# A change to a kernel

A Trainium2 kernel in raw Bass. Each change is traced through the code before it is run; then its result is given, and at the end why.

## The kernel

This version passes the check below. Parts that the changes do not touch are left out, as marked.

~~~python
from contextlib import ExitStack
import concourse.bass as bass
from concourse import mybir
F32 = mybir.dt.float32
F32R = mybir.dt.float32r
ALU = mybir.AluOpType
ACT = mybir.ActivationFunctionType
P = 128
BATCH, SEQ, DM = 4, 2048, 512
DI, DS, KC = 1024, 16, 4
EPS = 1e-5
NB = DM // P
ND = DI // P
PAD_L, PAD_R = 1, 2
FT = 512
FJ = FT // P
FC = SEQ // FT
NX = FC
T = 256
TJ = T // P
TH = T + PAD_L + PAD_R
MC = SEQ // T
SG = 4
NG = DS // SG
NU = NG * ND
NH = 4
NM = 2
NL = 4
ROW = SEQ + PAD_L + PAD_R
TAIL = T + TH
def ffn_phase(nc, name, x_in, w_r, w_k, w_v, mu_r, mu_k, out, hT_pad=None):
    mixer = hT_pad is not None
    x_v = x_in.rearrange("b (c j p) d -> (b c) p j d", c=FC, p=P)
    out_v = out.rearrange("b (c j p) d -> (b c) p j d", c=FC, p=P)
    with ExitStack() as ctx:
        def sb(n, shape, dt=F32):
            return ctx.enter_context(nc.sbuf_tensor(f"{name}_{n}", shape, dt))
        def sem(n):
            return ctx.enter_context(nc.semaphore(f"{name}_{n}"))
# ... lines 40 to 42 left out
        mu = sb("mu", [P, 2, NB])
        half = sb("half", [P, FJ])
        x = sb("x", [P, NX, FJ, DM])
        stats = sb("stats", [P, FJ, 6])
# ... lines 47 to 66 left out
        ps_kr = [ctx.enter_context(nc.psum_tensor(f"{name}_ps_kr{n}", [P, 512], F32)) for n in range(2)]
        ps_v = [ctx.enter_context(nc.psum_tensor(f"{name}_ps_v{n}", [P, 512], F32)) for n in range(2)]
        ps_t = [ctx.enter_context(nc.psum_tensor(f"{name}_ps_t{n}", [P, 512], F32)) for n in range(2)]
# ... lines 70 to 104 left out
        def over_chunks(eng, prologue, body):
            if prologue:
                prologue()
            with eng.Fori(0, BATCH - 1) as b:
                for c in range(FC):
                    body(b, c, FC * b + c, 0)
            for c in range(FC):
                body(BATCH - 1, c, FC * (BATCH - 1) + c, FC - c)
        def norms_before_2(i, left):
            return 2 * i + 3 - {1: 2, 2: 1}.get(left, 0)
        @block.sync
        def _(sp):
# ... lines 117 to 131 left out
            def body(b, c, i, left):
                sp.wait_ge(s_xs if mixer else s_x1, i + 1)
                sp.dma_start(out_v[i], x[:, c]).then_inc(s_out, 16)
                if left == 0:
                    sp.wait_ge(s_out, 16 * (i + 1))
                    sp.dma_start(x[:, c], x_v[i + NX]).then_inc(s_x[c], 16)
                if mixer:
                    sp.wait_ge(s_t2c, NB * (i + 1))
                    sp.dma_start(hT_pad[:, :, bass.ds(ROW * b + PAD_L + c * FT, FT)], h2T[:, :, 0:FT]).then_inc(s_ht, 16)
# ... lines 141 to 145 left out
        def _(pool):
            nc.gpsimd.memset(ident[:, :], 0.0).then_inc(s_id, 1)
            nc.gpsimd.memset(half[:, :], -0.5).then_inc(s_id, 1)
            pool.wait_ge(s_id, 2)
            nc.gpsimd.affine_select(out=ident[:, :], in_=ident[:, :], compare_op=ALU.not_equal, fill=1.0,
# ... lines 151 to 153 left out
            def power(which, k):
                pool.wait_ge(s_ve, k + 1)
                nc.gpsimd.tensor_tensor(rstd[:, which], ve[:, which], half[:, :], ALU.pow).then_inc(s_rs, 1)
            def shift(i, slot):
                pool.wait_ge(s_tc, NB * (i + 1))
                pool.wait_ge(s_prev, i + 1)
                if not (isinstance(i, int) and i == 0):
                    pool.wait_ge(s_xr, i)
                nc.gpsimd.tensor_tensor(dsh[:, :, :], xhT[:, slot, :, 1:FT + 1], xhT[:, slot, :, 0:FT],
                                        ALU.subtract).then_inc(s_dsh, 1)
            def prologue():
                power(0, 0)
                shift(0, 0)
                power(0, 1)
                shift(1, 1)
                power(0, 2)
            def body(b, c, i, left):
                if left == 0 or left > 2:
                    shift(i + 2, c % 2)
                if mixer:
                    power(1, norms_before_2(i, left))
                    pool.wait_ge(s_h2, FJ * (i + 1))
                    nc.gpsimd.tensor_tensor(x[:, c], x[:, c], h2[:, :, :], ALU.add).then_inc(s_xs, 1)
                if left == 0 or left > 3:
                    power(0, norms_before_2(i, left) + 1 if mixer else i + 3)
            over_chunks(pool, prologue, body)
        @block.scalar
        def _(act):
            def copy_weights():
                for g in range(3 * NB):
                    act.wait_ge(s_wt, g + 1)
                    nc.scalar.activation(w_hi[:, g // NB, g % NB, :], ps_t[g % 2][:, :], ACT.Copy).then_inc(s_wh, 1)
            def copy_xhT(i, slot, seq_start):
                if not (isinstance(i, int) and i < 2):
                    act.wait_ge(s_xr, i - 1)
                if seq_start:
                    nc.scalar.activation(xhT[:, slot, :, 0], ident[:, 0:NB], ACT.Copy, scale=0.0).then_inc(s_prev, 1)
                else:
                    act.wait_ge(s_tc, NB * i)
                    nc.scalar.activation(xhT[:, slot, :, 0], xhT[:, 1 - slot, :, FT], ACT.Copy).then_inc(s_prev, 1)
                for f in range(NB):
                    act.wait_ge(s_t, NB * i + f + 1)
                    nc.scalar.activation(xhT[:, slot, f, 1:FT + 1], ps_t[f % 2][:, :], ACT.Copy).then_inc(s_tc, 1)
            def high_xk(i):
                if not (isinstance(i, int) and i == 0):
                    act.wait_ge(s_kr, 2 * NB * i - NB)
                act.wait_ge(s_mk, NB * (i + 1))
                nc.scalar.activation(xk_hi[:, :, :], mix[:, :, :], ACT.Copy).then_inc(s_hi, 1)
            def high_xr(i):
                if not (isinstance(i, int) and i == 0):
                    act.wait_ge(s_kr, 2 * NB * i)
                act.wait_ge(s_mr, NB * (i + 1))
                nc.scalar.activation(xr_hi[:, :, :], mix[:, :, :], ACT.Copy).then_inc(s_hi, 1)
            def copy_k(i):
                for d in range(NB):
                    act.wait_ge(s_kr, 2 * NB * i + d + 1)
                    nc.scalar.activation(ka[:, d, :], ps_kr[d % 2][:, :], ACT.Relu).then_inc(s_kre, 1)
                    act.wait_ge(s_kre, 2 * NB * i + d + 1)
                    nc.scalar.activation(ka[:, d, :], ka[:, d, :], ACT.Square).then_inc(s_sq, 1)
                    act.wait_ge(s_sq, NB * i + d + 1)
                    nc.scalar.activation(ka_hi[:, d, :], ka[:, d, :], ACT.Copy).then_inc(s_relu, 1)
            def copy_r(i):
                if not (isinstance(i, int) and i == 0):
                    act.wait_ge(s_x1, i)
                for j in range(FJ):
                    act.wait_ge(s_kr, 2 * NB * i + NB + j + 1)
                    nc.scalar.activation(rt[:, j, :], ps_kr[j % 2][:, :], ACT.Tanh, scale=0.5).then_inc(s_kre, 1)
            def prologue():
                act.wait_ge(s_id, 3)
                copy_weights()
                copy_xhT(0, 0, True)
                high_xk(0)
                high_xr(0)
                copy_k(0)
                copy_xhT(1, 1, False)
                high_xk(1)
                copy_r(0)
                high_xr(1)
            def body(b, c, i, left):
                if left == 0 or left > 2:
                    copy_xhT(i + 2, c % 2, c + 2 == FC)
                if left == 0 or left > 1:
                    copy_k(i + 1)
                if mixer:
                    act.wait_ge(s_ht, (2 * BATCH + 1) * 16 + 16 * i)
                    for f in range(NB):
                        act.wait_ge(s_t2, NB * i + f + 1)
                        nc.scalar.activation(h2T[:, f, 0:FT], ps_t[f % 2][:, :], ACT.Copy).then_inc(s_t2c, 1)
                if left == 0 or left > 2:
                    high_xk(i + 2)
                if left == 0 or left > 1:
                    copy_r(i + 1)
                if left == 0 or left > 2:
                    high_xr(i + 2)
            over_chunks(act, prologue, body)
        @block.vector
        def _(dve):
            V = nc.vector
            def norm(which, src, dst, k, done, before):
                st = 2 * FJ * k
                for j in range(FJ):
# ... lines 255 to 266 left out
            def norm1(i, slot, k, nth):
                dve.wait_ge(s_x[slot], 16 * nth)
                def free():
                    if not (isinstance(i, int) and i == 0):
                        dve.wait_ge(s_t, NB * i)
                norm(0, x[:, slot], hx, k, s_hx, free)
# ... lines 273 to 283 left out
            def mixed_k(i, slot):
                mixed(i, slot, 1, xk_lo, xk_hi, s_mk, s_xk)
            def mixed_r(i, slot):
                mixed(i, slot, 0, xr_lo, xr_hi, s_mr, s_xr)
            def split_k(i):
                for d in range(NB):
                    dve.wait_ge(s_relu, NB * i + d + 1)
                    V.tensor_tensor(ka_lo[:, d, :], ka[:, d, :], ka_hi[:, d, :].bitcast(F32),
                                    ALU.subtract).then_inc(s_ka, 1)
# ... lines 293 to 305 left out
            def body(b, c, i, left):
                for j in range(FJ):
                    dve.wait_ge(s_v, FJ * i + j + 1)
                    dve.wait_ge(s_kre, 2 * NB * i + NB + j + 1)
                    V.scalar_tensor_tensor(out=rt[:, j, :], in0=rt[:, j, :], scalar=1.0, in1=ps_v[j % 2][:, :],
                                           op0=ALU.add, op1=ALU.mult).then_inc(s_vt, 1)
                dve.wait_ge(s_vt, FJ * (i + 1))
                for j in range(FJ):
                    ins = V.scalar_tensor_tensor(out=x[:, c, j, :], in0=rt[:, j, :], scalar=0.25,
                                                 in1=x[:, c, j, :], op0=ALU.mult, op1=ALU.add)
                ins.then_inc(s_x1, 1)
                if mixer:
                    dve.wait_ge(s_x1, i + 1)
                    def free():
                        if left in (1, 2):
                            dve.wait_ge(s_t2, NB * i)
                            dve.wait_ge(s_xs, i)
                    norm(1, x[:, c], h2, norms_before_2(i, left), s_h2, free)
                if left == 0 or left > 1:
                    split_k(i + 1)
                if left == 0 or left > 2:
                    mixed_k(i + 2, c % 2)
                if left == 0 or left > 3:
                    nth = (b if c + 3 < FC else b + 1) + 1
                    norm1(i + 3, (c + 3) % NX, norms_before_2(i, left) + 1 if mixer else i + 3, nth)
                if left == 0 or left > 2:
                    mixed_r(i + 2, c % 2)
            over_chunks(dve, None, body)
        @block.tensor
        def _(pe):
            M = nc.tensor
            def turn_weights():
                for g in range(3 * NB):
                    if g >= 2:
                        pe.wait_ge(s_wc, g - 1)
                    for o in range(NB):
                        ins = M.transpose(ps_t[g % 2][:, o * P:(o + 1) * P],
                                          w_nat[g // NB][:, o, (g % NB) * P:(g % NB + 1) * P], ident[:, :])
                    ins.then_inc(s_wt, 1)
            def turn(i, src, ready, done, copied_before):
                pe.wait_ge(ready, FJ * (i + 1))
                for f in range(NB):
                    copied_before(f)
                    for j in range(FJ):
                        ins = M.transpose(ps_t[f % 2][:, j * P:(j + 1) * P], src[:, j, f * P:(f + 1) * P], ident[:, :])
                    ins.then_inc(done, 1)
            def turn1(i):
                def bank(f):
                    if f >= 2:
                        pe.wait_ge(s_tc, NB * i + f - 1)
                    elif mixer and not (isinstance(i, int) and i < 3):
                        pe.wait_ge(s_t2c, NB * (i - 2))
                    elif isinstance(i, int) and i == 0:
                        pe.wait_ge(s_wc, 3 * NB)
                    else:
                        pe.wait_ge(s_tc, NB * i)
                turn(i, hx, s_hx, s_t, bank)
            def turn2(i):
                def bank(f):
                    if f >= 2:
                        pe.wait_ge(s_t2c, NB * i + f - 1)
                    elif isinstance(i, int) and i >= BATCH * FC - 2:
                        pe.wait_ge(s_tc, NB * BATCH * FC)
                        if i == BATCH * FC - 1:
                            pe.wait_ge(s_t2c, NB * i)
                    else:
                        pe.wait_ge(s_tc, NB * (i + 3))
                turn(i, h2, s_h2, s_t2, bank)
            def bank_free(n, first):
                if not (first and n < 2):
                    pe.wait_ge(s_kre, n - 1)
            def split_product(ps, terms):
                last = len(terms) - 1
                for n, (a_hi, a_lo, b_hi, b_lo) in enumerate(terms):
                    M.matmul(ps, a_hi, b_lo, start=(n == 0), stop=False)
                    M.matmul(ps, a_hi, b_hi, start=False, stop=False)
                    ins = M.matmul(ps, a_lo, b_hi, start=False, stop=(n == last))
                return ins
            def k_products(i):
                pe.wait_ge(s_xk, i + 1)
                for d in range(NB):
                    bank_free(2 * NB * i + d, isinstance(i, int) and i == 0 and d < 2)
                    o = slice(d * P, (d + 1) * P)
                    ins = split_product(ps_kr[d % 2][:, :], [
                        (w_hi[:, 1, f, o], w_lo[:, 1, f, o], xk_hi[:, f, :], xk_lo[:, f, :]) for f in range(NB)])
                    ins.then_inc(s_kr, 1)
            def r_products(i):
                pe.wait_ge(s_xr, i + 1)
                for j in range(FJ):
                    bank_free(2 * NB * i + NB + j, False)
                    t = slice(j * P, (j + 1) * P)
                    ins = split_product(ps_kr[j % 2][:, :], [
                        (xr_hi[:, f, t], xr_lo[:, f, t], w_hi[:, 0, f, :], w_lo[:, 0, f, :]) for f in range(NB)])
                    ins.then_inc(s_kr, 1)
            def v_products(i, c):
                pe.wait_ge(s_ka, NB * (i + 1))
                for j in range(FJ):
                    if j >= 2 or not (c == 0):
                        pe.wait_ge(s_vt, FJ * i + (j - 1 if j >= 2 else 0))
                    t = slice(j * P, (j + 1) * P)
                    ins = split_product(ps_v[j % 2][:, :], [
                        (ka_hi[:, d, t], ka_lo[:, d, t], w_hi[:, 2, d, :], w_lo[:, 2, d, :]) for d in range(NB)])
                    ins.then_inc(s_v, 1)
            def prologue():
                pe.wait_ge(s_id, 3)
                pe.wait_ge(s_w, 5 * 16)
                turn_weights()
                turn1(0)
                k_products(0)
                turn1(1)
                r_products(0)
            def body(b, c, i, left):
                if left == 0 or left > 2:
                    turn1(i + 2)
                v_products(i, c)
                if left == 0 or left > 1:
                    k_products(i + 1)
                if mixer:
                    turn2(i)
                if left == 0 or left > 1:
                    r_products(i + 1)
            over_chunks(pe, prologue, body)
def bcast(ap, n):
    return ap.unsqueeze(1).to_broadcast([ap.shape[0], n, ap.shape[1]])
def mixer_phase(nc, hT_pad, xs_in, w_in, conv_w, conv_b, w_x, w_dt, b_dt, w_out, a_mat, d_vec, bc_dram, out):
    xs_v = xs_in.rearrange("b (c j p) d -> (b c) p j d", c=MC, p=P)
    out_v = out.rearrange("b (c j p) d -> (b c) p j d", c=MC, p=P)
    LAST = BATCH * MC - 1
    with ExitStack() as ctx:
        def sb(n, shape):
            return ctx.enter_context(nc.sbuf_tensor(f"mx_{n}", shape, F32))
        def sem(n):
            return ctx.enter_context(nc.semaphore(f"mx_{n}"))
# ... lines 439 to 445 left out
        bdt = sb("bdt", [P, ND])
        a_sb = sb("a", [P, ND, DS])
        d_sb = sb("d", [P, ND])
        hst = sb("hst", [P, ND, DS])
# ... lines 450 to 452 left out
        en = sb("en", [P, 2, T])
        dl = sb("dl", [P, NL, T])
        du = sb("du", [P, 2, T])
        zs = sb("zs", [P, 2, T])
        gy = sb("gy", [P, 2, T])
        bs = sb("bs", [P, NG, SG, T])
        cs = sb("cs", [P, NG, SG, T])
        bc = sb("bc", [2 * DS, T])
        dbu = sb("dbu", [P, NM, SG, T])
        hp = sb("hp", [P, NH, SG, T])
        xo = sb("xo", [P, TJ, DM])
        ps_y = [ctx.enter_context(nc.psum_tensor(f"mx_ps_y{n}", [P, 512], F32)) for n in range(2)]
        ps_da = [ctx.enter_context(nc.psum_tensor(f"mx_ps_da{n}", [P, 2, T], F32)) for n in range(2)]
        ps_o = [ctx.enter_context(nc.psum_tensor(f"mx_ps_o{n}", [P, DM], F32)) for n in range(TJ)]
        ps_m = [ctx.enter_context(nc.psum_tensor(f"mx_ps_m{n}", [P, 512], F32)) for n in range(2)]
        s_id = sem("ident_made")
        s_w = sem("weights_loaded")
        s_mean = sem("w_in_mean")
        s_cen = sem("w_in_centred")
        s_prep = sem("weights_scaled")
        s_ht = [sem(f"hT_loaded{n}") for n in range(2)]
# ... lines 474 to 481 left out
        s_ct = sem("conv_tanh")
        s_u = sem("u_ready")
        s_bc = sem("bc_copied")
        s_bcd = sem("bc_stored")
# ... lines 486 to 491 left out
        s_dl = sem("delta_ready")
        s_du = sem("du_ready")
        s_m1 = sem("dbu_ready")
        s_da = sem("da_ready")
        s_sc = sem("scanned")
        s_m2 = sem("hc_ready")
        s_pr = sem("pairs_added")
# ... lines 499 to 505 left out
        s_o = sem("out_ready")
        s_out = sem("out_stored")
        s_rst = sem("state_zeroed")
        block = ctx.enter_context(nc.Block())
        mean_w = hp[:, 0, 0, 0:P]
        AT = {
            "in": [n - NU for n in (2, 4, 6, 8, 11, 14, 17, 20)],
            "bc": [24 - NU],
            "dt": [NG * b - 2 * NG - 1 for b in range(ND)],
            "gate": [NG * b + 1 for b in range(ND)],
        }
        AT["dt0"] = [n - 1 for n in AT["dt"]]
        DT_EARLY = 4
        YG_AT = [NG * b + NG + 3 for b in range(ND)]
        OUT_AT = [n + 1 for n in YG_AT]
        EVAC_AT = [OUT_AT[-1] + 1]
        TAP, TANH, SILU = 1, 2, 2
        GATE, COPY = 1, 1
        RELU, EXP = 1, 1
        LOG_AT = [AT["dt"][b] + 2 for b in range(1, ND, 2)]
        PAIR_LAG, SUM_LAG = 2, 3
        PAIRED = [n % NG != 0 for n in range(NU)]
        def due(units, n, i, lag=0):
            shifts = (1, 0) if is0(i) else (1, 0, -1)
            return [(b, s) for s in shifts for b, at in enumerate(units) if at + lag == n - NU * s]
        def is0(i):
            return isinstance(i, int) and i == 0
        order = []
        for n in range(NU):
            for kind, units in (("bc", "bc"), ("gate", "gate"), ("in", "in"), ("dt", "dt0")):
                order += [(kind, b, s) for b, s in due(AT[units], n, 0)]
        first_order = [(kind, b) for kind, units in (("in", "in"), ("bc", "bc"), ("dt", "dt0"))
                       for b, at in enumerate(AT[units]) if at < 0]
        def shift(kind, b):
            return 1 if AT[kind][b] < 0 else 0
        def bank(kind, b, c, cp):
            s = shift(kind, b)
            if is0(c) and s:
                return ps_m[first_order.index((kind, b)) % 2]
            return ps_m[(len(first_order) + len(order) * ((cp - s) % 2) + order.index((kind, b, s))) % 2]
        def over_chunks(eng, prologue, body, sequence=None, epilogue=None):
            if prologue:
                prologue()
            if sequence:
                sequence(0)
            body(0, 0)
            body(1, 1)
            with eng.Fori(1, MC // 2) as c2:
                for par in range(2):
                    body(2 * c2 + par, par)
            with eng.Fori(1, BATCH) as b:
                if sequence:
                    sequence(b)
                with eng.Fori(0, MC // 2) as c2:
                    for par in range(2):
                        body(MC * b + 2 * c2 + par, par)
            if epilogue:
                epilogue()
        @block.sync
        def _(sp):
# ... lines 566 to 577 left out
            def load_hT(b, c, par):
                sp.dma_start(hT[:, par], hT_pad[:, :, bass.ds(ROW * b + T * c, TH)]).then_inc(s_ht[par], 16)
            def spread(g, dst, done, first):
                rows = bc_dram[first + SG * g:first + SG * (g + 1), :].rearrange("s t -> (s t)")
                sp.dma_start(dst[:, g].rearrange("p s t -> p (s t)"),
                             rows.unsqueeze(0).to_broadcast([P, SG * T])).then_inc(done[g], 16)
            def store_bc(i):
                sp.wait_ge(s_bc, 16 * (i + 1))
                sp.dma_start(bc_dram[:, :], bc[:, :]).then_inc(s_bcd, 16)
                sp.wait_ge(s_bcd, 16 * (i + 1))
            def chunk(i, par, b_next, c_next):
# ... lines 589 to 592 left out
                for g in range(NG):
                    sp.wait_ge(s_m1, NU * i + NU - NG + g + 1)
                    spread(g, bs, s_bl, 0)
                    sp.wait_ge(s_m2, NU * i + NU - NG + g + 1)
                    spread(g, cs, s_cl, DS)
                    if g == 0:
# ... lines 599 to 608 left out
            def last_pair(b):
                for par in range(2):
                    chunk(MC * b + MC - 2 + par, par, b + 1, par)
# ... lines 612 to 617 left out
            with sp.Fori(1, BATCH) as b:
# ... lines 619 to 621 left out
                last_pair(b)
            sp.wait_ge(s_out, 16 * (LAST + 1))
        @block.gpsimd
        def _(pool):
            G = nc.gpsimd
# ... lines 627 to 631 left out
            def pairs(c, n):
                if PAIRED[n]:
                    k = n % NH
                    pool.wait_ge(s_m2, NU * c + n + 1)
                    G.tensor_tensor(hp[:, k, 0:2, :], hp[:, k, 0:2, :], hp[:, k, 2:4, :], ALU.add).then_inc(s_pr, 1)
            def body(i, par):
                for n in range(NU):
                    b, g = divmod(n, NG)
                    if g == 0:
                        pool.wait_ge(s_dl, ND * i + b + 1)
                        G.tensor_tensor(du[:, b % 2, :], dl[:, b % NL, :], u[:, par, b, :], ALU.mult).then_inc(s_du, 1)
                    if b == 0:
                        pool.wait_ge(s_bl[g], 16 * (i + 1))
                    if g == 0:
                        pool.wait_ge(s_du, ND * i + b + 1)
                    if not (is0(i) and n < NM):
                        pool.wait_ge(s_sc, 2 * NU * i + 2 * (n - NM + 1))
                    G.tensor_tensor(dbu[:, n % NM], bs[:, g], bcast(du[:, b % 2, :], SG), ALU.mult).then_inc(s_m1, 1)
                    if n >= PAIR_LAG:
                        pairs(i, n - PAIR_LAG)
                    elif not is0(i):
                        pairs(i - 1, NU + n - PAIR_LAG)
            over_chunks(pool, None, body, None, lambda: [pairs(LAST, n) for n in range(NU - PAIR_LAG, NU)])
        @block.scalar
        def _(act):
            A = nc.scalar
            def tap0(c, cp, b):
                act.wait_ge(s_pi, ND * c + b + 1)
                A.activation(u[:, cp, b, :], bank("in", b, c, cp)[:, 0:T], ACT.Identity, scale=cw[:, 0, b:b + 1],
                             bias=cb[:, b:b + 1]).then_inc(s_c0, 1)
            def conv_tanh(c, cp, b):
                act.wait_ge(s_cq, ND * c + b + 1)
                A.activation(ct[:, b % 2, :], u[:, cp, b, :], ACT.Tanh).then_inc(s_ct, 1)
            def copy_bc(c, cp):
                act.wait_ge(s_pb, c + 1)
                if not is0(c):
                    act.wait_ge(s_bcd, 16 * c)
                A.activation(bc[:, :], bank("bc", 0, c, cp)[0:2 * DS, 0:T], ACT.Copy).then_inc(s_bc, 16)
            def relu(c, cp, b):
                ps = bank("dt", b, c, cp)[:, 0:T]
                act.wait_ge(s_pd, ND * c + b + 1)
                A.activation(en[:, b % 2, :], ps, ACT.Abs, bias=bdt[:, b:b + 1]).then_inc(s_abs, 1)
                A.activation(dl[:, b % NL, :], ps, ACT.Relu, bias=bdt[:, b:b + 1]).then_inc(s_rl, 1)
            def exp_neg(c, b):
                act.wait_ge(s_abs, ND * c + b + 1)
                A.activation(en[:, b % 2, :], en[:, b % 2, :], ACT.Exp, scale=-1.0).then_inc(s_en, 1)
            def log(c, pair):
                act.wait_ge(s_en, ND * c + 2 * pair + 2)
                A.activation(en[:, :, :], en[:, :, :], ACT.Ln, bias=1.0).then_inc(s_sp, 1)
            def gate_tanh(c, cp, b):
                act.wait_ge(s_pz, ND * c + b + 1)
                if b >= 2 or not is0(c):
                    act.wait_ge(s_g, ND * c + b - 1)
                A.activation(zs[:, b % 2, :], bank("gate", b, c, cp)[:, 0:T], ACT.Tanh, scale=0.5).then_inc(s_zt, 1)
            def prologue():
                act.wait_ge(s_w, 16 * 9)
                act.wait_ge(s_prep, 3)
                for b in range(ND):
                    tap0(0, 0, b)
                    conv_tanh(0, 0, b)
                copy_bc(0, 0)
                A.preload_act_table_set("natural_log_exp_and_others")
                for b in range(2):
                    relu(0, 0, b)
                    exp_neg(0, b)
                log(0, 0)
                A.preload_act_table_set("exp_and_others")
            def body(i, par):
                for n in range(NU):
                    b, g = divmod(n, NG)
                    if g == 0:
                        act.wait_ge(s_dl, ND * i + b + 1)
                    for half in range(2):
                        if not (is0(i) and n == 0):
                            act.wait_ge(s_sc, 2 * NU * i + 2 * n - 1 + half + (1 if n == 0 and half == 0 else 0))
                        for k in range(2):
                            s = SG * g + 2 * half + k
                            ins = A.activation(ps_da[half][:, k, :], dl[:, b % NL, :], ACT.Exp, scale=a_sb[:, b, s:s + 1])
                        ins.then_inc(s_da, 1)
                        if half == 0:
                            for bb, s in due(AT["in"], n, i, TAP):
                                tap0(i + s, (par + s) % 2, bb)
                            for bb, s in due(AT["dt"], n, i, RELU):
                                relu(i + s, (par + s) % 2, bb)
                            for pair, s in due(LOG_AT, n, i):
                                A.preload_act_table_set("natural_log_exp_and_others")
                                log(i + s, pair)
                                A.preload_act_table_set("exp_and_others")
                    for bb, s in due(AT["gate"], n, i, GATE):
                        gate_tanh(i + s, (par + s) % 2, bb)
                    for bb, s in due(AT["in"], n, i, TANH):
                        conv_tanh(i + s, (par + s) % 2, bb)
                    for bb, s in due(AT["bc"], n, i, COPY):
                        copy_bc(i + s, (par + s) % 2)
                    for bb, s in due(AT["dt"], n, i, EXP):
                        exp_neg(i + s, bb)
            over_chunks(act, prologue, body)
        @block.vector
        def _(dve):
            V = nc.vector
# ... lines 732 to 743 left out
            def conv(c, cp, b, step):
                q = u[:, cp, b, :]
                if step == 1:
                    dve.wait_ge(s_c0, ND * c + b + 1)
                else:
                    dve.wait_ge(s_cv, (KC - 2) * (ND * c + b) + step - 1)
                V.scalar_tensor_tensor(out=q, in0=bank("in", b, c, cp)[:, step:step + T], scalar=cw[:, step, b:b + 1],
                                       in1=q, op0=ALU.mult, op1=ALU.add).then_inc(s_cq if step == KC - 1 else s_cv, 1)
            def silu(c, cp, b):
                dve.wait_ge(s_ct, ND * c + b + 1)
                q = u[:, cp, b, :]
                V.scalar_tensor_tensor(out=q, in0=ct[:, b % 2, :], scalar=1.0, in1=q,
                                       op0=ALU.add, op1=ALU.mult).then_inc(s_u, 1)
            def add_log(c, pair):
                d = dl[:, 2 * pair % NL:2 * pair % NL + 2, :]
                dve.wait_ge(s_sp, ND // 2 * c + pair + 1)
                V.tensor_tensor(d, d, en[:, :, :], ALU.add).then_inc(s_dl, 2)
            def gate(c, cp, b):
                dve.wait_ge(s_zt, ND * c + b + 1)
                z = zs[:, b % 2, :]
                V.scalar_tensor_tensor(out=z, in0=z, scalar=1.0, in1=bank("gate", b, c, cp)[:, 0:T],
                                       op0=ALU.add, op1=ALU.mult).then_inc(s_zs, 1)
            def gated(c, cp, b):
                y = gy[:, b % 2, :]
                dve.wait_ge(s_r, NU * c + NG * (b + 1))
                if b >= 2 or not is0(c):
                    dve.wait_ge(s_po, ND * c + b - 1)
                V.scalar_tensor_tensor(out=y, in0=u[:, cp, b, :], scalar=d_sb[:, b:b + 1],
                                       in1=ps_y[b % 2][:, 0:T], op0=ALU.mult, op1=ALU.add).then_inc(s_yd, 1)
                dve.wait_ge(s_zs, ND * c + b + 1)
                dve.wait_ge(s_yd, ND * c + b + 1)
                V.tensor_tensor(y, y, zs[:, b % 2, :], ALU.mult).then_inc(s_g, 1)
            def residual(c):
                dve.wait_ge(s_po, ND * (c + 1))
                dve.wait_ge(s_x, 16 * (c + 1))
                for j in range(TJ):
                    ins = V.tensor_tensor(xo[:, j, :], ps_o[j][:, :], xo[:, j, :], ALU.add)
                ins.then_inc(s_o, 1)
            def keep(c, n):
                b, g = divmod(n, NG)
                dve.wait_ge(s_sc, 2 * (NU * c + n + 1))
                V.tensor_copy(hst[:, b, SG * g:SG * (g + 1)], hp[:, n % NH, :, T - 1]).then_inc(s_st, 1)
            def times_c(c, n):
                b, g = divmod(n, NG)
                if b == 0:
                    dve.wait_ge(s_cl[g], 16 * (c + 1))
                h = hp[:, n % NH]
                dve.wait_ge(s_st, NU * c + n + 1)
                V.tensor_tensor(h, h, cs[:, g], ALU.mult).then_inc(s_m2, 1)
            def scans(i, n, half):
                b, g = divmod(n, NG)
                dve.wait_ge(s_da, 2 * (NU * i + n) + half + 1)
                for k in range(2):
                    s = 2 * half + k
                    ins = V.tensor_tensor_scan(hp[:, n % NH, s, :], ps_da[half][:, k, :], dbu[:, n % NM, s, :],
                                               hst[:, b, SG * g + s:SG * g + s + 1], ALU.mult, ALU.add)
                ins.then_inc(s_sc, 1)
            def prologue():
                weights()
                for b in range(ND):
                    for step in range(1, KC):
                        conv(0, 0, b, step)
                    silu(0, 0, b)
                add_log(0, 0)
            seq = {}
            def sequence(b):
                if not is0(b):
                    dve.wait_ge(s_st, NU * MC * b)
                V.memset(hst[:, :, :], 0.0).then_inc(s_rst, 1)
                seq["now"] = b
            def finish(i, par, n):
                for b, s in due(AT["in"], n, i, SILU):
                    silu(i + s, (par + s) % 2, b)
                for b, s in due(AT["gate"], n, i, GATE):
                    gate(i + s, (par + s) % 2, b)
                for pair, s in due(LOG_AT, n, i):
                    add_log(i + s, pair)
                for b, s in due(YG_AT, n, i):
                    gated(i + s, (par + s) % 2, b)
                for _, s in due(EVAC_AT, n, i):
                    residual(i + s)
            def body(i, par):
                for n in range(NU):
                    steps = [[] for _ in range(KC)]
                    for b, s in due(AT["in"], n, i, TAP):
                        for step in range(1, KC):
                            steps[step].append(lambda b=b, s=s, step=step: conv(i + s, (par + s) % 2, b, step))
                    if n == 0:
                        if not is0(i):
                            dve.wait_ge(s_st, NU * i)
                        dve.wait_ge(s_rst, seq["now"] + 1)
                    dve.wait_ge(s_m1, NU * i + n + 1)
                    if not (is0(i) and n < NH):
                        dve.wait_ge(s_r, NU * i + n - NH + 1)
                    scans(i, n, 0)
                    if n > 0:
                        keep(i, n - 1)
                    for step in steps[1]:
                        step()
                    scans(i, n, 1)
                    for step in steps[2]:
                        step()
                    if n > 0:
                        times_c(i, n - 1)
                    elif not is0(i):
                        times_c(i - 1, NU - 1)
                    for step in steps[3]:
                        step()
                    finish(i, par, n)
                keep(i, NU - 1)
            def epilogue():
                times_c(LAST, NU - 1)
                for b, at in enumerate(YG_AT):
                    if at >= NU:
                        gated(LAST, LAST % 2, b)
                residual(LAST)
            over_chunks(dve, prologue, body, sequence, epilogue)
        @block.tensor
        def _(pe):
            M = nc.tensor
            def evacuated(kind, b, c):
                if kind == "in":
                    pe.wait_ge(s_cq, ND * c + b + 1)
                elif kind == "bc":
                    pe.wait_ge(s_bc, 16 * (c + 1))
                elif kind == "dt":
                    pe.wait_ge(s_rl, ND * c + b + 1)
                else:
                    pe.wait_ge(s_zs, ND * c + b + 1)
            def bank_free(kind, b, c):
                s = shift(kind, b)
                if is0(c) and s:
                    at = first_order.index((kind, b))
                    if at >= 2:
                        evacuated(*first_order[at - 2], 0)
                    else:
                        pe.wait_ge(s_cen, 2 * DI // 512)
                    return
                i, at = c - s, order.index((kind, b, s))
                if at >= 2:
                    before = order[at - 2]
                    evacuated(before[0], before[1], i + before[2])
                elif is0(i):
                    evacuated(*first_order[at - 2], 0)
                else:
                    before = order[at - 2]
                    evacuated(before[0], before[1], i - 1 + before[2])
            def input_product(c, cp, b):
                bank_free("in", b, c)
                if b == 0:
                    pe.wait_ge(s_ht[cp], 8 * (c - cp) + 16)
                ps = bank("in", b, c, cp)
                for f in range(NB):
                    ins = M.matmul(ps[:, 0:TH], w_in_sb[:, f, b * P:(b + 1) * P], hT[:, cp, f, :],
                                   start=(f == 0), stop=(f == NB - 1))
                ins.then_inc(s_pi, 1)
            def gate_product(c, cp, b):
                bank_free("gate", b, c)
                ps = bank("gate", b, c, cp)
                for f in range(NB):
                    ins = M.matmul(ps[:, 0:T], w_in_sb[:, f, DI + b * P:DI + (b + 1) * P], hT[:, cp, f, PAD_L:PAD_L + T],
                                   start=(f == 0), stop=(f == NB - 1))
                ins.then_inc(s_pz, 1)
            def bc_product(c, cp):
                bank_free("bc", 0, c)
                pe.wait_ge(s_u, ND * (c + 1))
                for k in range(ND):
                    ins = M.matmul(bank("bc", 0, c, cp)[0:2 * DS, 0:T], w_x_sb[:, k, :], u[:, cp, k, :],
                                   start=(k == 0), stop=(k == ND - 1))
                ins.then_inc(s_pb, 1)
            def dt_products(c, cp, b, ks):
                if ks[0] == 0:
                    bank_free("dt", b, c)
                    pe.wait_ge(s_u, ND * (c + 1))
                for k in ks:
                    ins = M.matmul(bank("dt", b, c, cp)[:, 0:T], w_dt_sb[:, k, b * P:(b + 1) * P],
                                   u[:, cp, k, :], start=(k == 0), stop=(k == ND - 1), skip_group_check=True)
                if ks[-1] == ND - 1:
                    ins.then_inc(s_pd, 1)
            def out_product(c, b):
                pe.wait_ge(s_g, ND * c + b + 1)
                if b == 0 and not is0(c):
                    pe.wait_ge(s_o, c)
                for j in range(TJ):
                    ins = M.matmul(ps_o[j][:, :], gy[:, b % 2, j * P:(j + 1) * P], w_out_sb[:, b, :],
                                   start=(b == 0), stop=(b == ND - 1), skip_group_check=True)
                ins.then_inc(s_po, 1)
            def sum_states(c, n):
                b, g = divmod(n, NG)
                if g == 0 and (b >= 2 or not is0(c)):
                    pe.wait_ge(s_yd, ND * c + b - 1)
                if PAIRED[n]:
                    pe.wait_ge(s_pr, sum(PAIRED) * c + sum(PAIRED[:n + 1]))
                else:
                    pe.wait_ge(s_m2, NU * c + n + 1)
                states = SG // 2 if PAIRED[n] else SG
                for k in range(states):
                    ins = M.matmul(ps_y[b % 2][:, 0:T], ident[:, :], hp[:, n % NH, k, :],
                                   start=(g == 0 and k == 0), stop=(g == NG - 1 and k == states - 1),
                                   skip_group_check=True)
                ins.then_inc(s_r, 1)
            def prologue():
                pe.wait_ge(s_id, 3)
                pe.wait_ge(s_w, 16 * 9)
                for c in range(2 * DI // 512):
                    if c >= 2:
                        pe.wait_ge(s_cen, c - 1)
                    for f in range(NB):
                        ins = M.matmul(ps_m[c % 2][:, :], mean_w, w_in_sb[:, f, 512 * c:512 * (c + 1)],
                                       start=(f == 0), stop=(f == NB - 1))
                    ins.then_inc(s_mean, 1)
                pe.wait_ge(s_prep, 3)
                for kind, b in first_order:
                    if kind == "in":
                        input_product(0, 0, b)
                    elif kind == "bc":
                        bc_product(0, 0)
                    else:
                        dt_products(0, 0, b, range(ND))
            def body(i, par):
                for n in range(NU):
                    if n >= SUM_LAG:
                        sum_states(i, n - SUM_LAG)
                    elif not is0(i):
                        sum_states(i - 1, NU + n - SUM_LAG)
                    for b, s in due(OUT_AT, n, i):
                        out_product(i + s, b)
                    for b, s in due(AT["dt"], n, i):
                        dt_products(i + s, (par + s) % 2, b, range(DT_EARLY, ND))
                    for b, s in due(AT["bc"], n, i):
                        bc_product(i + s, (par + s) % 2)
                    for b, s in due(AT["gate"], n, i):
                        gate_product(i + s, (par + s) % 2, b)
                    for b, s in due(AT["in"], n, i):
                        input_product(i + s, (par + s) % 2, b)
                    for b, s in due(AT["dt0"], n, i):
                        dt_products(i + s, (par + s) % 2, b, range(DT_EARLY))
            def epilogue():
                for n in range(NU, NU + NG + SUM_LAG + 2):
                    if n - SUM_LAG < NU:
                        sum_states(LAST, n - SUM_LAG)
                    for b, at in enumerate(OUT_AT):
                        if at == n:
                            out_product(LAST, b)
            over_chunks(pe, prologue, body, None, epilogue)
def program(nc, inp, w_in, conv_w, conv_b, w_x, w_dt, b_dt, w_out, a_mat, d_vec, w_r, w_k, w_v, mu_r, mu_k, out):
    xs = nc.dram_tensor("xs_scratch", (BATCH, SEQ, DM), F32).ap()
    x2 = nc.dram_tensor("x2_scratch", (BATCH, SEQ, DM), F32).ap()
    hT_pad = nc.dram_tensor("hT_scratch", (P, NB, BATCH * ROW + TAIL), F32).ap()
    bc_dram = nc.dram_tensor("bc_scratch", (2 * DS, T), F32).ap()
    ffn_phase(nc, "f1", inp, w_r, w_k, w_v, mu_r, mu_k, xs, hT_pad)
    mixer_phase(nc, hT_pad, xs, w_in, conv_w, conv_b, w_x, w_dt, b_dt, w_out, a_mat, d_vec, bc_dram, x2)
    ffn_phase(nc, "f2", x2, w_r, w_k, w_v, mu_r, mu_k, out)
_INS = ["L0_attn_inp", "L0_attn_W_in", "L0_attn_conv_w", "L0_attn_conv_b", "L0_attn_W_x", "L0_attn_W_dt",
        "L0_attn_b_dt", "L0_attn_W_out", "L0_attn_A", "L0_attn_D", "L0_ffn_W_r", "L0_ffn_W_k", "L0_ffn_W_v",
        "L0_ffn_mu_r", "L0_ffn_mu_k"]
def kernel(**inputs):
# ... lines 1001 to 1005 left out
    for name in _INS:
        a = np.ascontiguousarray(inputs[name])
        arrays[f"in_{name}"] = a
        args.append(nc.dram_tensor(f"in_{name}", a.shape, mybir.dt.from_np(a.dtype), kind="ExternalInput").ap())
    args.append(nc.dram_tensor("out_dram", (BATCH, SEQ, DM), F32, kind="ExternalOutput").ap())
# ... lines 1011 to 1014 left out
~~~

## The check

Each version is built for the chip and then run in the instruction-level simulator with its race detector on. The run must end, and the outputs must be finite and agree with the reference within bounds. A version can fail by a data race, a semaphore race, a deadlock, NaN or inf, wrong values, a read of memory that it has not written, or a refusal by the build. The simulator fills memory that was never written with NaN and refuses most reads of bytes that still belong to an earlier tile. The race detector takes semaphore waits and drains, with what follows from them, as order. Queue order serves between TensorE's matmuls and transposes, except in the row-tile case below; on another engine it does not order a compute instruction's write after an earlier compute instruction's read, whatever the distance. It also counts as data races, when nothing orders them, two engines on one PSUM bank and 32-partition quadrant, reads included; two matmuls from different row tiles of one tiling mode into one bank and quadrant; and two Pool instructions in which different Q7 cores both read or both write the same 16 partitions, the cores being counted from each operand's start partition. A wait on an engine's compute instruction covers its earlier compute instructions. Most reads of SBUF or PSUM bytes last written under another tensor's name are refused, padding included.

## Change 1, to the kernel above

~~~diff
--- before.py
+++ after.py
@@ -25,7 +25,9 @@
 NU = NG * ND
 NH = 4
 NM = 2
-NL = 4
+NL = 8
+NA = 4
+NP = 4
 ROW = SEQ + PAD_L + PAD_R
 TAIL = T + TH
 def ffn_phase(nc, name, x_in, w_r, w_k, w_v, mu_r, mu_k, out, hT_pad=None):
@@ -458,13 +460,13 @@
         bs = sb("bs", [P, NG, SG, T])
         cs = sb("cs", [P, NG, SG, T])
         bc = sb("bc", [2 * DS, T])
+        da = sb("da", [P, NA, SG, T])
         dbu = sb("dbu", [P, NM, SG, T])
         hp = sb("hp", [P, NH, SG, T])
         xo = sb("xo", [P, TJ, DM])
         ps_y = [ctx.enter_context(nc.psum_tensor(f"mx_ps_y{n}", [P, 512], F32)) for n in range(2)]
-        ps_da = [ctx.enter_context(nc.psum_tensor(f"mx_ps_da{n}", [P, 2, T], F32)) for n in range(2)]
         ps_o = [ctx.enter_context(nc.psum_tensor(f"mx_ps_o{n}", [P, DM], F32)) for n in range(TJ)]
-        ps_m = [ctx.enter_context(nc.psum_tensor(f"mx_ps_m{n}", [P, 512], F32)) for n in range(2)]
+        ps_m = [ctx.enter_context(nc.psum_tensor(f"mx_ps_m{n}", [P, 512], F32)) for n in range(NP)]
         s_id = sem("ident_made")
         s_w = sem("weights_loaded")
         s_mean = sem("w_in_mean")
@@ -509,21 +511,21 @@
         block = ctx.enter_context(nc.Block())
         mean_w = hp[:, 0, 0, 0:P]
         AT = {
-            "in": [n - NU for n in (2, 4, 6, 8, 11, 14, 17, 20)],
+            "in": [n - NU for n in (0, 2, 4, 6, 8, 10, 12, 14)],
             "bc": [24 - NU],
-            "dt": [NG * b - 2 * NG - 1 for b in range(ND)],
+            "dt": [NG * b - 3 * NG for b in range(ND)],
             "gate": [NG * b + 1 for b in range(ND)],
         }
         AT["dt0"] = [n - 1 for n in AT["dt"]]
         DT_EARLY = 4
-        YG_AT = [NG * b + NG + 3 for b in range(ND)]
+        YG_AT = [NG * b + NG + 4 for b in range(ND)]
         OUT_AT = [n + 1 for n in YG_AT]
         EVAC_AT = [OUT_AT[-1] + 1]
-        TAP, TANH, SILU = 1, 2, 2
-        GATE, COPY = 1, 1
-        RELU, EXP = 1, 1
-        LOG_AT = [AT["dt"][b] + 2 for b in range(1, ND, 2)]
-        PAIR_LAG, SUM_LAG = 2, 3
+        TAP, TANH, SILU = 2, 4, 4
+        GATE, COPY = 2, 2
+        RELU, EXP, ADD = 2, 2, 1
+        LOG_AT = [AT["dt"][b] + 3 for b in range(1, ND, 2)]
+        PAIR_LAG, SUM_LAG = 2, 4
         PAIRED = [n % NG != 0 for n in range(NU)]
         def due(units, n, i, lag=0):
             shifts = (1, 0) if is0(i) else (1, 0, -1)
@@ -534,15 +536,16 @@
         for n in range(NU):
             for kind, units in (("bc", "bc"), ("gate", "gate"), ("in", "in"), ("dt", "dt0")):
                 order += [(kind, b, s) for b, s in due(AT[units], n, 0)]
+        order.append(("skip", 0, 0))
         first_order = [(kind, b) for kind, units in (("in", "in"), ("bc", "bc"), ("dt", "dt0"))
                        for b, at in enumerate(AT[units]) if at < 0]
         def shift(kind, b):
-            return 1 if AT[kind][b] < 0 else 0
+            return 1 if AT["dt0" if kind == "dt" else kind][b] < 0 else 0
         def bank(kind, b, c, cp):
             s = shift(kind, b)
             if is0(c) and s:
-                return ps_m[first_order.index((kind, b)) % 2]
-            return ps_m[(len(first_order) + len(order) * ((cp - s) % 2) + order.index((kind, b, s))) % 2]
+                return ps_m[first_order.index((kind, b)) % NP]
+            return ps_m[(len(first_order) + len(order) * ((cp - s) % 2) + order.index((kind, b, s))) % NP]
         def over_chunks(eng, prologue, body, sequence=None, epilogue=None):
             if prologue:
                 prologue()
@@ -661,6 +664,8 @@
                              bias=cb[:, b:b + 1]).then_inc(s_c0, 1)
             def conv_tanh(c, cp, b):
                 act.wait_ge(s_cq, ND * c + b + 1)
+                if b >= 2 or not is0(c):
+                    act.wait_ge(s_u, ND * c + b - 1)
                 A.activation(ct[:, b % 2, :], u[:, cp, b, :], ACT.Tanh).then_inc(s_ct, 1)
             def copy_bc(c, cp):
                 act.wait_ge(s_pb, c + 1)
@@ -670,6 +675,8 @@
             def relu(c, cp, b):
                 ps = bank("dt", b, c, cp)[:, 0:T]
                 act.wait_ge(s_pd, ND * c + b + 1)
+                if b % 2 == 0 and not (is0(c) and b == 0):
+                    act.wait_ge(s_dl, ND * c + b)
                 A.activation(en[:, b % 2, :], ps, ACT.Abs, bias=bdt[:, b:b + 1]).then_inc(s_abs, 1)
                 A.activation(dl[:, b % NL, :], ps, ACT.Relu, bias=bdt[:, b:b + 1]).then_inc(s_rl, 1)
             def exp_neg(c, b):
@@ -691,10 +698,13 @@
                     conv_tanh(0, 0, b)
                 copy_bc(0, 0)
                 A.preload_act_table_set("natural_log_exp_and_others")
-                for b in range(2):
-                    relu(0, 0, b)
-                    exp_neg(0, b)
-                log(0, 0)
+                for b in range(ND):
+                    if AT["dt"][b] + RELU < 0:
+                        relu(0, 0, b)
+                    if AT["dt"][b] + EXP < 0:
+                        exp_neg(0, b)
+                    if b % 2 and LOG_AT[b // 2] < 0:
+                        log(0, b // 2)
                 A.preload_act_table_set("exp_and_others")
             def body(i, par):
                 for n in range(NU):
@@ -702,11 +712,11 @@
                     if g == 0:
                         act.wait_ge(s_dl, ND * i + b + 1)
                     for half in range(2):
-                        if not (is0(i) and n == 0):
-                            act.wait_ge(s_sc, 2 * NU * i + 2 * n - 1 + half + (1 if n == 0 and half == 0 else 0))
+                        if half == 0 and not (is0(i) and n < NA):
+                            act.wait_ge(s_sc, 2 * NU * i + 2 * (n - NA + 1))
                         for k in range(2):
                             s = SG * g + 2 * half + k
-                            ins = A.activation(ps_da[half][:, k, :], dl[:, b % NL, :], ACT.Exp, scale=a_sb[:, b, s:s + 1])
+                            ins = A.activation(da[:, n % NA, s % SG, :], dl[:, b % NL, :], ACT.Exp, scale=a_sb[:, b, s:s + 1])
                         ins.then_inc(s_da, 1)
                         if half == 0:
                             for bb, s in due(AT["in"], n, i, TAP):
@@ -716,7 +726,8 @@
                             for pair, s in due(LOG_AT, n, i):
                                 A.preload_act_table_set("natural_log_exp_and_others")
                                 log(i + s, pair)
-                                A.preload_act_table_set("exp_and_others")
+                    if due(LOG_AT, n, i):
+                        A.preload_act_table_set("exp_and_others")
                     for bb, s in due(AT["gate"], n, i, GATE):
                         gate_tanh(i + s, (par + s) % 2, bb)
                     for bb, s in due(AT["in"], n, i, TANH):
@@ -795,7 +806,7 @@
                 dve.wait_ge(s_da, 2 * (NU * i + n) + half + 1)
                 for k in range(2):
                     s = 2 * half + k
-                    ins = V.tensor_tensor_scan(hp[:, n % NH, s, :], ps_da[half][:, k, :], dbu[:, n % NM, s, :],
+                    ins = V.tensor_tensor_scan(hp[:, n % NH, s, :], da[:, n % NA, s, :], dbu[:, n % NM, s, :],
                                                hst[:, b, SG * g + s:SG * g + s + 1], ALU.mult, ALU.add)
                 ins.then_inc(s_sc, 1)
             def prologue():
@@ -804,7 +815,9 @@
                     for step in range(1, KC):
                         conv(0, 0, b, step)
                     silu(0, 0, b)
-                add_log(0, 0)
+                for pair, at in enumerate(LOG_AT):
+                    if at + ADD < 0:
+                        add_log(0, pair)
             seq = {}
             def sequence(b):
                 if not is0(b):
@@ -816,7 +829,7 @@
                     silu(i + s, (par + s) % 2, b)
                 for b, s in due(AT["gate"], n, i, GATE):
                     gate(i + s, (par + s) % 2, b)
-                for pair, s in due(LOG_AT, n, i):
+                for pair, s in due(LOG_AT, n, i, ADD):
                     add_log(i + s, pair)
                 for b, s in due(YG_AT, n, i):
                     gated(i + s, (par + s) % 2, b)
@@ -873,21 +886,19 @@
             def bank_free(kind, b, c):
                 s = shift(kind, b)
                 if is0(c) and s:
-                    at = first_order.index((kind, b))
-                    if at >= 2:
-                        evacuated(*first_order[at - 2], 0)
+                    at = first_order.index((kind, b)) - NP
+                    if at >= 0:
+                        evacuated(*first_order[at], 0)
                     else:
                         pe.wait_ge(s_cen, 2 * DI // 512)
                     return
-                i, at = c - s, order.index((kind, b, s))
-                if at >= 2:
-                    before = order[at - 2]
-                    evacuated(before[0], before[1], i + before[2])
-                elif is0(i):
-                    evacuated(*first_order[at - 2], 0)
-                else:
-                    before = order[at - 2]
-                    evacuated(before[0], before[1], i - 1 + before[2])
+                i, at = c - s, order.index((kind, b, s)) - NP
+                if at < 0 and is0(i):
+                    evacuated(*first_order[at], 0)
+                    return
+                if order[at][0] == "skip":
+                    at -= NP
+                evacuated(order[at][0], order[at][1], i + order[at][2] - (1 if at < 0 else 0))
             def input_product(c, cp, b):
                 bank_free("in", b, c)
                 if b == 0:
@@ -962,14 +973,11 @@
                         dt_products(0, 0, b, range(ND))
             def body(i, par):
                 for n in range(NU):
-                    if n >= SUM_LAG:
-                        sum_states(i, n - SUM_LAG)
-                    elif not is0(i):
-                        sum_states(i - 1, NU + n - SUM_LAG)
                     for b, s in due(OUT_AT, n, i):
                         out_product(i + s, b)
                     for b, s in due(AT["dt"], n, i):
-                        dt_products(i + s, (par + s) % 2, b, range(DT_EARLY, ND))
+                        if not (is0(i + s) and shift("dt", b)):
+                            dt_products(i + s, (par + s) % 2, b, range(DT_EARLY, ND))
                     for b, s in due(AT["bc"], n, i):
                         bc_product(i + s, (par + s) % 2)
                     for b, s in due(AT["gate"], n, i):
@@ -978,13 +986,17 @@
                         input_product(i + s, (par + s) % 2, b)
                     for b, s in due(AT["dt0"], n, i):
                         dt_products(i + s, (par + s) % 2, b, range(DT_EARLY))
+                    if n >= SUM_LAG:
+                        sum_states(i, n - SUM_LAG)
+                    elif not is0(i):
+                        sum_states(i - 1, NU + n - SUM_LAG)
             def epilogue():
                 for n in range(NU, NU + NG + SUM_LAG + 2):
-                    if n - SUM_LAG < NU:
-                        sum_states(LAST, n - SUM_LAG)
                     for b, at in enumerate(OUT_AT):
                         if at == n:
                             out_product(LAST, b)
+                    if n - SUM_LAG < NU:
+                        sum_states(LAST, n - SUM_LAG)
             over_chunks(pe, prologue, body, None, epilogue)
 def program(nc, inp, w_in, conv_w, conv_b, w_x, w_dt, b_dt, w_out, a_mat, d_vec, w_r, w_k, w_v, mu_r, mu_k, out):
     xs = nc.dram_tensor("xs_scratch", (BATCH, SEQ, DM), F32).ap()
~~~

### Trace

1. Hunks in order.
- Constants: NL goes from 4 to 8; NA = 4 and NP = 4 are new.
- Buffers: `da` [P,4,4,256] in SBUF replaces two `ps_da` banks, and `ps_m` has four banks.
- Schedule: `AT`, `YG_AT`, all lags but PAIR_LAG, `LOG_AT` and SUM_LAG = 4 change.
- Banks: `order` gains a "skip" entry, `shift` uses dt0, and `bank` is modulo NP.
- ACT: `conv_tanh` waits on s_u and `relu` waits on s_dl. The prologue is driven by lags. The s_sc wait trails by NA units. Exps write `da`, and the closing preload moves after half 1.
- DVE: scans read `da`, and `add_log` moves by ADD = 1.
- PE: `bank_free` is rewritten, the dt second half is guarded, and `sum_states` moves to the end of the iteration, in the epilogue too.

2. Space. PSUM is ps_y 2 + ps_o 2 + ps_m 4 = 8 banks, exactly what there is. For SBUF, the large tensors (w_in 32768, w_dt 32768, w_out 16384, bs/cs/u/hp/da 16384 each, hT 8288, dl 8192, dbu 8192, xo 4096) and the small ones come to about 206656 bytes, inferring shapes of hidden declarations from use. The Trainium skill's SBUF page gives about 208 KiB = 212992 usable. It fits, with roughly 6 KiB spare.

3. Schedule numbers.
- in = -32, -30 … -18; bc = -8; dt = -12, -8, -4, 0, 4, 8, 12, 16; dt0 is one less; gate = 1, 5 … 29.
- LOG_AT = -5, 3, 11, 19; adds at -4, 4, 12, 20. YG = 4b+8, OUT = 4b+9, EVAC = 38.
- `first_order` has 8 in + bc + dt0..dt3 = 13 entries.
- `order`: in0(n0), gate0(1), in1(2), dt4(3), in2(4), gate1(5), in3(6), dt5(7), in4, gate2, in5, dt6, in6, gate3, in7(14), dt7(15), gate4(17), dt0(19), gate5(21), dt1(23), bc(24), gate6(25), dt2(27), gate7(29), dt3(31), skip: 26.

4. Does the bank rotation close? Two bodies advance 52 positions, and 52 % 4 = 0, so using only the parity is consistent. `bank_free` looks four positions back. For body 0, idx 0..3 map to first_order[-4..-1] = dt0..dt3, positions 9..12, correct. For later bodies idx 0, 1, 2 map to dt2, gate7, dt3; their chunk is `i + order[at][2] - 1`, that is i, i-1, i. idx 3 meets skip, and `at -= NP` gives -5 = gate6 at index 21. The distance is 26+3-21 = 8, the same bank. It holds.

5. dt3 straddles bodies: first half at n = 31 for chunk i+1, second half at n = 0 of the next body. Would chunk 0 be done twice? The PE prologue does all eight k for dt3, and `if not (is0(i + s) and shift("dt", b))` skips it at body 0, n = 0. Its relu is due at 0+2, not in the prologue, and body 0 runs it at n = 2 on the first_order bank. The last body leaves a half group for chunk LAST+1. It is never read, and its bank is its own.

6. Can PE wait on something too late? DVE(n) waits for s_r of unit n-4, now made at the end of PE(n), so PE(n) may depend only on DVE up to n-1.
- Evacuations: PE(4) needs in0 from DVE(2). PE(5) needs gate0 from DVE(3). PE(7) needs dt4 from ACT(6). PE(23) needs dt7 from ACT(18). PE(25) needs dt0 from ACT(22). PE(31) needs bc from ACT(26).
- The tight one is PE(2) needing dt3's relu in ACT(2) half 0. That needs s_pd from PE(0), s_pi from PE(0) and an old s_sc, so there is no cycle.
- PE(19) waits for s_u of all eight; the last silu is DVE(18), whose s_ct comes from ACT(18), whose s_cq comes from DVE(16).
- `out_product` at 4b+9 follows `gated` at DVE(4b+8), whose s_r up to unit 4b+3 is made at PE(4b+7).
- `sum_states` of unit 4b at PE(4b+4) needs s_yd of b-2, made at DVE(4b).

7. Pool: pairs(n-4) runs in Pool(n-2), after dbu(n-2), which needs scans of n-4. Its s_m2 comes from DVE(n-3). So s_r of unit n-4 is reachable before DVE(n).

8. SP: `input_product` of chunk i+1 is now at PE(0), ahead of `sum_states` of the previous unit 28. A load behind s_m2 of unit 31 would close a cycle, since that increment comes from DVE(0), which needs that sum. The hidden lines 589-592 and 599-608 partly decide this. The printed part opens an `if g == 0:` block right after s_m2 of unit 28, made in DVE(29). A load there closes no cycle; its location is not visible, so this remains a residual risk, not a finding.

9. `da` slots: ACT at n waits `s_sc >= 64i + 2(n - 3)`, both scan halves of unit n-4, the previous owner of slot n % 4. At n = 0, i = 1 this is 58, unit 28. `s % SG` = 2·half + k matches the scan's index. s_da still counts per half, and `dve.wait_ge(s_da, 2 * (NU * i + n) + half + 1)` orders the first read.

10. ACT now runs up to four units ahead; what did its old waits cover?
- dl: relu(i+1,0) at n = 22 rewrites slot 0. ACT has waited on scans through unit 18, which follow the exps and Pool's du read of units 0..3. b3 at n = 2 and b7 at n = 18 overwrite slots whose last reads were the previous chunk's units 15 and 31, also covered.
- en: relu at even b waits `s_dl >= 8c + b`, the add that last read en. For b = 0, 2, 4, 6 at n = 22, 30, 6, 14, the adds are at DVE 20, 28, 4, 12, so no deadlock. Odd b inherits the wait.
- ct: `s_u >= 8c + b - 1` is the silu of two earlier.

11. u: tap0(i+1,b) overwrites chunk i-1's u and waits only on s_pi. Before `input_product` at 32+2b, PE passed `out_product` at 4b+9, which waited on s_g; for b = 7 that is 37 against 46. Pool's du read precedes the sums PE waited for, and PE's own u reads precede s_pi. Ordered.

12. zs: gate_tanh at 4b+3 waits for s_g of b-2, made at DVE(4b). In ps_m, ACT and DVE reads are chained by s_c0 or s_zt, and PE waits on s_cq or s_zs. No two engines meet in a bank. ps_y keeps its s_yd wait.

13. Prologue: ACT does relu/exp for b = 0, 1, 2 and log(0,0) at b = 1. relu(0,0,2) waits s_dl 2, which DVE's prologue add supplies since -5+1 < 0. PE's dt3 waits bc's copy, issued by ACT earlier. log(0,1) at n = 3 follows exp b3 at n = 2; the add at n = 4 precedes ACT's s_dl wait at n = 8.

14. Tables: half 1 Exps at log units run under `natural_log_exp_and_others`, which the Trainium skill's ScalarE page says holds both exp and ln. The preload back comes before any Tanh of that unit.

15. Epilogue: PE n = 32..41 sums units 28..31 and does outs at 33 and 37. `gated` b6 needs sums to unit 27, made in PE(31). DVE does b6 and b7 since 32 and 36 are >= NU. Counts match.

16. Weighing: no fault is found in the printed lines. The riskiest new access is ACT's write of `da[:, n % NA]` ahead of the scans, closed by `act.wait_ge(s_sc, 2 * NU * i + 2 * (n - NA + 1))`. What remains is the hidden place of the hT load, which could only give a hang. The forecast is a pass.

Verdict before the run: it passes the check (chance of passing: 82 in 100).

### Result

The version passed the check.

## Why change 1 passed

A near version failed with a data race:

~~~text
PsumBankConflict: PSUM bank conflict (core 0): PE WRITE(mx_ps_m0) and the earlier Activation READ(mx_ps_m0) both use PSUM bank 4, partitions 0-31, and nothing orders them: the earlier instruction is Activation instruction #483 and engine PE is only synchronized with Activation instructions through #470.
Prior Instruction I-5687 : ACT Activation out=[dt.float32@mx_dl_set+768:[[1024, 128], [1, 256]]] in=[dt.float32@mx_ps_m0_set:[[512, 128], [1, 256]], dt.float32@mx_bdt_set+3:[[8, 128], [1, 1]], 1, 0] func=ActivationFunctionType.Relu  update:S[mx_dt_relu]++1
[cut]
~~~

From that version to this one:

~~~diff
--- before.py
+++ after.py
@@ -26,5 +26,5 @@
 NH = 4
 NM = 2
-NL = 4
+NL = 8
 NA = 4
 NP = 4
@@ -512,5 +512,5 @@
         mean_w = hp[:, 0, 0, 0:P]
         AT = {
-            "in": [n - NU for n in (1, 3, 5, 7, 9, 11, 13, 15)],
+            "in": [n - NU for n in (0, 2, 4, 6, 8, 10, 12, 14)],
             "bc": [24 - NU],
             "dt": [NG * b - 3 * NG for b in range(ND)],
@@ -894,12 +894,10 @@
                     return
                 i, at = c - s, order.index((kind, b, s)) - NP
+                if at < 0 and is0(i):
+                    evacuated(*first_order[at], 0)
+                    return
                 if order[at][0] == "skip":
                     at -= NP
-                if at >= 0:
-                    evacuated(order[at][0], order[at][1], i + order[at][2])
-                elif is0(i):
-                    evacuated(*first_order[at], 0)
-                else:
-                    evacuated(order[at][0], order[at][1], i - 1 + order[at][2])
+                evacuated(order[at][0], order[at][1], i + order[at][2] - (1 if at < 0 else 0))
             def input_product(c, cp, b):
                 bank_free("in", b, c)
~~~

The easiest place to break is the bank reuse at body 0. There, `order` index 3 is dt4, whose bank position is 13 + 3 = 16, so it uses `ps_m[0]`. Four positions earlier is dt3 of chunk 0, `first_order` index 12, also bank 0. `order[-1]` is the "skip" entry, but `first_order` has no skip. The new code therefore tests `if at < 0 and is0(i):` first and calls `evacuated(*first_order[at], 0)` with at = -1. That waits s_rl >= 4, dt3's relu, which ACT runs at n = 2.

The near version did `at -= NP` first. That made at = -5, and `first_order[-5]` is bc, so PE waited for s_bc, an earlier ACT instruction. Its message fits: the unordered ACT read is a Relu from `mx_ps_m0` with bias `mx_bdt_set+3` into `mx_dl_set+768`, slot 3 (256 × 3), so dt3. PE was synchronized only through #470, while the read is #483. The PE writer is not printed; it is likely dt4's first matmul.

The rule is in the check's text (two engines on one bank and quadrant count as a race), and the Trainium skill's PSUM page describes the collision on trn2. In later bodies, the shift past skip to gate6, eight positions back, is right. The near version's NL = 4 and its "in" times do not explain the message.

The trace in hindsight. Step 4 decided it: it took body 0 apart from later bodies and mapped index 3 to `first_order[-1]`, dt3, which is exactly what the near version got wrong. Step 5 added that dt3's relu runs at n = 2. Step 16 ranked the `da` write as riskiest; the nearby failure was in the bank wait. Step 2 inferred some shapes and step 8 rested on left-out lines for the hT load; the pass settles that the space suffices and that no hang occurs in the simulator. Chip timing was not run.

To carry over. When a rotation of PSUM banks gets a padding entry, check the wait of the first body apart from the steady state: the index that lands on the padding must still reach the real previous user in the prologue's list.
